# A change to a kernel

A Trainium2 kernel in raw Bass. Each change is traced through the code before it is run; then its result is given, and at the end why.

## The inputs

From the reference program:

~~~python
kernel_name = 'mk_perceiver_d1_seqx_r2_905a87'
~~~

The reference program's inputs, by name, type and shape:

~~~text
x: float32 [16, 128, 512]
ctx_1024: float32 [16, 2048, 512]
L0_xattn_w_cq: float32 [512]
L0_xattn_b_cq: float32 []
L0_xattn_w_c: float32 [512]
L0_xattn_b_c: float32 []
L0_xattn_w_q: float32 [512]
L0_xattn_b_q: float32 []
L0_xattn_W_l: float32 [512, 2048]
L0_xattn_b_l: float32 [512]
L0_attn_Wq: float32 [512, 512]
L0_attn_Wk: float32 [512, 512]
L0_attn_Wv: float32 [512, 512]
L0_ffn_Wg: float32 [512, 32]
L0_ffn_W1: float32 [32, 512, 256]
L0_ffn_W2: float32 [32, 256, 512]
L0_ffn_W3: float32 [32, 512, 256]
L0_ffn_Ws1: float32 [512, 512]
L0_ffn_Ws2: float32 [512, 512]
L0_ffn_Ws3: float32 [512, 512]
~~~

## The kernel

This version passes the check below. Parts that the changes do not touch are left out, as marked.

~~~python
from contextlib import ExitStack
import concourse.bass as bass
from concourse import mybir
ALU = mybir.AluOpType
ACT = mybir.ActivationFunctionType
AX = mybir.AxisListType
F32 = mybir.dt.float32
F32R = mybir.dt.float32r
I32 = mybir.dt.int32
U32 = mybir.dt.uint32
MAX_OVER_PARTITIONS = bass.bass_isa.ReduceOp.max
P = 128
B = 16
D = 512
KD = D // P
CTX = 2048
BANK = 512
EPS = 1e-5
class Tally:
    def __init__(self, sem, per, credit=0):
        self.sem, self.per, self.credit = sem, per, credit
    def value(self, batch, k):
        return batch * self.per + (self.credit + k)
# ... lines 24 to 30 left out
    def sb(self, name, shape, dt=F32):
        return self.stack.enter_context(self.nc.sbuf_tensor(f"{self.phase}_{name}", shape, dt))
# ... lines 33 to 36 left out
    def tally(self, name, per, credit=0):
        return Tally(self.sem(name), per, credit)
def product(nc, out, stationary, moving, first, last):
    (sh, sl), (mh, ml) = stationary, moving
    nc.tensor.matmul(out, sh, mh, start=first, stop=False)
    nc.tensor.matmul(out, sh, ml, start=False, stop=False)
    return nc.tensor.matmul(out, sl, mh, start=False, stop=last)
def cross_attention(nc, x, ctx_rows, ctx_cols, w_cq, w_c, w_q, b_cq, b_c, b_q, W_lT, b_l, ident_in, x1_out):
    QC = CTX // BANK
# ... lines 46 to 53 left out
    with ExitStack() as stack:
# ... lines 55 to 57 left out
        ident = m.sb("ident", [P, P])
# ... lines 59 to 85 left out
        neg_max = m.sb("neg_max", [P, 1])
        probs = m.sb("probs", [P, CTX])
# ... lines 88 to 106 left out
        turn = [m.ps("turn0", [P, BANK]), m.ps("turn1", [P, BANK])]
# ... lines 108 to 130 left out
        scored = m.tally("scored", QC, QC)
        max_done = m.tally("max_done", QC + 1)
        tok_max_done = m.tally("tok_max_done", 1)
        all_max_done = m.tally("all_max_done", 1)
        exp_done = m.tally("exp_done", QC)
        tok_exp_done = m.tally("tok_exp_done", 1)
        sum_steps = m.tally("sum_steps", 2, 1)
        probs_turned = m.tally("probs_turned", QC, 1)
# ... lines 139 to 279 left out
        def _(act):
# ... lines 281 to 290 left out
            def exps(b):
# ... lines 292 to 294 left out
                for q in range(QC):
                    nc.scalar.activation(probs[:, q * BANK:(q + 1) * BANK], scores[:, q, :], ACT.Exp,
                                         bias=neg_max[:], accum_out=chunk_sum[:, q:q + 1]).then_inc(exp_done.sem, 1)
# ... lines 298 to 391 left out
        def _(dve):
            V = nc.vector
            def low(out, raw, hi):
                return V.tensor_tensor(out, raw, hi.bitcast(F32), ALU.subtract)
# ... lines 396 to 409 left out
            def norm(b, r):
                dve.wait_ge(rstd_steps.sem, rstd_steps.value(b, 2))
                V.tensor_scalar(c[:], x_in[:, r, :], mean_var[:, 0:1], rstd[:], ALU.subtract, ALU.mult).then_inc(norm_steps.sem, 1)
                dve.wait_ge(norm_steps.sem, norm_steps.value(b, 3))
                V.tensor_tensor_reduce(out=cw[:], in0=c[:], in1=w_c_rows[:], scale=1.0, scalar=0.0,
                                       op0=ALU.mult, op1=ALU.add, accum_out=row_dot[:]).then_inc(norm_steps.sem, 1)
            def normed_weighted(b):
                dve.wait_ge(cT_done.sem, cT_done.value(b, 1))
                dve.wait_ge(norm_steps.sem, norm_steps.value(b, 4))
                for k in range(KD):
                    V.tensor_scalar(cw[:, k * P:(k + 1) * P], cT[:, k * P:(k + 1) * P], w_cq_col[:, k:k + 1],
                                    w_q_col[:, k:k + 1], ALU.mult, ALU.add).then_inc(cw_done.sem, 1)
            def normed_weighted_low(b):
                dve.wait_ge(cw_hi_done.sem, cw_hi_done.value(b, 1))
                low(cw_lo[:], cw[:], cw_hi[:]).then_inc(cw_lo_done.sem, 1)
            def chunk_maximum(b, q):
                dve.wait_ge(scored.sem, scored.value(b, q + 1))
                V.reduce_max(chunk_max[:, q:q + 1], scores[:, q, :], AX.X).then_inc(max_done.sem, 1)
            def row_maximum(b):
                dve.wait_ge(max_done.sem, max_done.value(b, QC))
                V.tensor_reduce(neg_max[:], chunk_max[:], AX.X, ALU.max, negate=True).then_inc(max_done.sem, 1)
                dve.wait_ge(max_done.sem, max_done.value(b, QC + 1))
                V.tensor_scalar(tok_max[:], row_dot[:], neg_max[:], bias_sum[:], ALU.subtract, ALU.add).then_inc(tok_max_done.sem, 1)
            def probsT_low(b, g):
                dve.wait_ge(probsT_hi_done.sem, probsT_hi_done.value(b, g + 1))
                low(probsT_lo[:, g % 2, :], turn[g % 2][:] if g < 3 else turn[0][:], probsT_hi[:, g % 2, :]).then_inc(probsT_lo_done.sem, 1)
            def sums(b):
                dve.wait_ge(exp_done.sem, exp_done.value(b, QC))
                V.reduce_sum(row_sum[:], chunk_sum[:], AX.X).then_inc(sum_steps.sem, 1)
# ... lines 439 to 441 left out
            def token_part(b):
# ... lines 443 to 445 left out
                V.tensor_scalar(q2c[:], q2c_ps, tok_inv[:], None, ALU.mult).then_inc(q2c_steps.sem, 1)
                dve.wait_ge(q2c_steps.sem, q2c_steps.value(b, 2))
                for k in range(KD):
                    V.tensor_scalar(cq2c[:, k * P:(k + 1) * P], cT[:, k * P:(k + 1) * P], q2c[:, k:k + 1],
                                    None, ALU.mult).then_inc(q2c_steps.sem, 1)
# ... lines 451 to 453 left out
            V.reduce_sum(bias_sum[:], biases[:], AX.X).then_inc(bias_done, 1)
# ... lines 455 to 460 left out
            def weight_low_part(w):
                dve.wait_ge(weight_hi, w + 1)
                V.tensor_tensor(wl_lo[:, w * NJ:(w + 1) * NJ, :].rearrange("p j d -> p (j d)"), raw[:, w % RAW, :],
                                wl_hi[:, w * NJ:(w + 1) * NJ, :].rearrange("p j d -> p (j d)").bitcast(F32),
                                ALU.subtract).then_inc(weight_lo, 1)
# ... lines 466 to 482 left out
            def step(b, r, i, more):
# ... lines 484 to 511 left out
                V.tensor_tensor(cc2q[:], turn[1][:], cT_held[:], ALU.mult).then_inc(cc2q_done.sem, 1)
                low(c2qT_lo[:], turn[1][:], c2qT_hi[:]).then_inc(c2qT_lo_done.sem, 1)
# ... lines 514 to 516 left out
                low(cc2q_lo[:], cc2q[:], cc2q_hi[:]).then_inc(cc2q_lo_done.sem, 1)
# ... lines 518 to 531 left out
        def _(pe):
            def turn_normed(b):
                pe.wait_ge(norm_steps.sem, norm_steps.value(b, 3))
                pe.wait_ge(probsT_lo_done.sem, probsT_lo_done.value(b, -2))
                for k in range(KD):
                    last = nc.tensor.transpose(turn[1][:, k * P:(k + 1) * P], c[:, k * P:(k + 1) * P], ident[:])
                last.then_inc(c_turned.sem, 1)
            def score(b, q):
                for k in range(KD):
                    u = 2 * q + k // KH
                    if k % KH == 0:
                        pe.wait_ge(lo_done.sem, lo_done.value(b, u + 1))
                    ks = slice(k * P, (k + 1) * P)
                    last = product(nc, scores[:, q, :], (cw_hi[:, ks], cw_lo[:, ks]),
                                   (ctx_hi[:, u, k % KH, :], ctx_lo[:, u, k % KH, :]), k == 0, k == KD - 1)
                last.then_inc(scored.sem, 1)
            def turn_probs(b, g):
                pe.wait_ge(exp_done.sem, exp_done.value(b, g + 1))
                if g == 0:
                    pe.wait_ge(probsT_lo_done.sem, probsT_lo_done.value(b, 0))
                elif g == 1:
                    pe.wait_ge(cc2q_done.sem, cc2q_done.value(b, 0))
                    pe.wait_ge(c2qT_lo_done.sem, c2qT_lo_done.value(b, 0))
                    pe.wait_ge(cT_done.sem, cT_done.value(b, 1))
                else:
                    pe.wait_ge(probsT_lo_done.sem, probsT_lo_done.value(b, g - 1 if g == 2 else 3))
                to = turn[g % 2] if g < 3 else turn[0]
                for t in range(4):
                    h, j = 2 * g + t // NJ, t % NJ
                    last = nc.tensor.transpose(to[:, t * P:(t + 1) * P],
                                               probs[:, h * NJ * P + j:(h + 1) * NJ * P:NJ], ident[:])
                last.then_inc(probs_turned.sem, 1)
# ... lines 564 to 580 left out
            def sum_tokens(b):
                pe.wait_ge(tok_exp_done.sem, tok_exp_done.value(b, 1))
                pe.wait_ge(exp_done.sem, exp_done.value(b, QC))
# ... lines 584 to 594 left out
            def step(b, more):
# ... lines 596 to 623 left out
                if more:
                    score(b + 1, 2)
                    score(b + 1, 3)
# ... lines 627 to 633 left out
H = 16
HD = D // H
# ... lines 636 to 638 left out
G = 4
# ... lines 640 to 651 left out
NBLOCKS = 56
TURNS = NBLOCKS // ROWS
def self_attention_and_routing(nc, x1_in, W_qkT, W_vT, W_g, W_s13, W_s2, ident_in, before_in, normed_out, acc_out,
# ... lines 655 to 661 stand in the diff
        wqk = [m.sb("wqk_hi", [P, KD, 2 * D], F32R), m.sb("wqk_lo", [P, KD, 2 * D], F32R)]
        wv = [m.sb("wv_hi", [P, KD, D], F32R), m.sb("wv_lo", [P, KD, D], F32R)]
        ws13 = [m.sb("ws13_hi", [P, KD, 2 * D], F32R), m.sb("ws13_lo", [P, KD, 2 * D], F32R)]
# ... lines 665 to 667 left out
        ident = m.sb("ident", [P, P])
        before = m.sb("before", [P, P])
# ... lines 670 to 673 left out
        xnT_hi = m.sb("xnT_hi", [P, KD, G * P], F32R)
        xnT_lo = m.sb("xnT_lo", [P, KD, G * P], F32R)
        stats = m.sb("stats", [P, 6])
# ... lines 677 to 687 stand in the diff
        hT = m.sb("hT", [P, G * P])
        hT_hi = m.sb("hT_hi", [P, CF, G * P], F32R)
        hT_lo = m.sb("hT_lo", [P, CF, G * P], F32R)
# ... lines 691 to 712 left out
        scatter_to = m.sb("scatter_to", [P, G * TOPK], I32)
        tokens_f = m.sb("tokens_f", [P, G])
        pair = m.sb("pair", [P, G * TOPK, 2], I32)
# ... lines 716 to 723 stand in the diff
        const_landed = m.sem("const_landed")
        setup = m.sem("setup")
        cleared = m.sem("cleared")
        NW = 6
        w_landed = [m.sem("w_landed0"), m.sem("w_landed1")]
        w_hi = m.sem("w_hi")
        w_lo = m.sem("w_lo")
        x_landed = m.tally("x_landed", 16)
        x_moved = m.tally("x_moved", G, 1)
        norm_steps = m.tally("norm_steps", 3 * 2 * G)
        rstd_steps = m.tally("rstd_steps", 2 * 2 * G)
        turned = m.tally("turned", 2 * G, 1)
        xnT_hi_done = m.tally("xnT_hi_done", 2 * G)
# ... lines 737 to 752 stand in the diff
        mixed_done = m.tally("mixed_done", G, 1)
        mix_steps = m.tally("mix_steps", 6 * G, 1)
# ... lines 755 to 763 left out
        down_done = m.tally("down_done", G, 1)
# ... lines 765 to 772 left out
        zeroed = m.sem("zeroed")
        block = stack.enter_context(nc.Block())
# ... lines 775 to 784 stand in the diff
                  (flat(W_vT), wv, slice(0, KD)),
                  (flat(W_s13[:, :half, :]), ws13, slice(0, half)), (flat(W_s13[:, half:, :]), ws13, slice(half, KD)),
                  (flat(W_s2), ws2, slice(0, CF))]
        @block.sync
        def _(sp):
            grant(sp, normed_stored[0], normed_stored[1], acc_stored[0], acc_stored[1])
            sp.dma_start(x[:], x1_in[0:G].rearrange("b p d -> p b d")).then_inc(x_landed.sem, 16)
            for dst, src in ((ident[:], ident_in), (before[:], before_in), (wg_raw[:], W_g)):
# ... lines 793 to 803 left out
            for n, (src, _, _) in enumerate(pieces):
                if n >= 2:
                    sp.wait_ge(w_lo, n)
                sp.dma_start(stage[n % 2], src).then_inc(w_landed[n % 2], 16)
            def step(g, more):
                for j in range(G):
                    if more and j == G - 1:
                        sp.wait_ge(probs_turned.sem, probs_turned.value(g, 4 * G))
# ... lines 812 to 824 left out
        def _(pool):
# ... lines 826 to 830 left out
            for j in range(G):
                nc.gpsimd.memset(v[:, j, :, HD:VW], 1.0)
# ... lines 833 to 838 left out
            pool.nop(nofuse=True)
# ... lines 840 to 842 left out
            def inverse_spread(g, n):
                pool.wait_ge(norm_steps.sem, norm_steps.value(g, 3 * n + 2))
                pool.nop(nofuse=True)
                nc.gpsimd.tensor_tensor(var_eps[:], mean_var[:, 1:2], eps_pow[:, 0:1], ALU.add).then_inc(rstd_steps.sem, 1)
# ... lines 847 to 878 stand in the diff
                for j in range(G):
                    for k in range(TOPK):
# ... lines 881 to 885 left out
                pool.nop(nofuse=True)
# ... lines 887 to 891 left out
        def _(act):
            def copy(out, src):
                return nc.scalar.activation(out, src, ACT.Copy)
            grant(act, probsT_read, hT_hi_done, x_moved)
            def normed_high(g, n):
                j = n % G
                act.wait_ge(turned.sem, turned.value(g, n + 1))
                if n < G:
                    act.wait_ge(up_done.sem, up_done.value(g, 0))
# ... lines 901 to 926 stand in the diff
                    act.wait_ge(mixed_done.sem, mixed_done.value(g, j))
                    copy(probsT[:, q * 4:q * 4 + 4, :], turn[q % 2][:].rearrange("p (h t) -> p h t", h=4)).then_inc(probsT_read.sem, 1)
            act.wait_ge(const_landed, 16 * 3)
            copy(flat(wg[0][:]), flat(wg_raw[:])).then_inc(w_hi, 1)
            def weight_high(n):
                _, (hi, _), ks = pieces[n]
                act.wait_ge(w_landed[n % 2], 16 * (n // 2 + 1))
                copy(flat(hi[:, ks, :]), stage[n % 2]).then_inc(w_hi, 1)
# ... lines 935 to 940 left out
            for n in range(2, NW):
                weight_high(n)
            def move_x(g, j):
                act.wait_ge(x_landed.sem, x_landed.value(g + 1, 16))
                act.wait_ge(acc_done.sem, acc_done.value(g, j + 1))
                copy(x[:, j, :], x_next[:, j, :]).then_inc(x_moved.sem, 1)
            def logits_out(g):
                act.wait_ge(logitsT_done.sem, logitsT_done.value(g, 1))
                act.wait_ge(logits_done.sem, logits_done.value(g, 0))
                copy(logitsT[:], work[1][0:E, :]).then_inc(logitsT_read.sem, 1)
            def shared_gate(g, c):
                act.wait_ge(up_done.sem, up_done.value(g, c + 1))
                act.wait_ge(h_steps.sem, h_steps.value(g, 2 * c - 1))
                nc.scalar.activation(gate[:], S[:, 2 * (c % 2), :], ACT.Tanh, scale=0.5).then_inc(gate_done.sem, 1)
                act.wait_ge(h_steps.sem, h_steps.value(g, 2 * c + 2))
                act.wait_ge(down_done.sem, down_done.value(g, 0))
# ... lines 957 to 971 stand in the diff
                        normed_high(g, G + j - 1)
                normed_high(g, 2 * G - 1)
# ... lines 974 to 976 left out
                nc.scalar.activation(shifted[:], shifted[:], ACT.Exp).then_inc(route_exp_done.sem, 1)
                nc.scalar.activation(top_shifted[:], top_shifted[:], ACT.Exp).then_inc(route_exp_done.sem, 1)
# ... lines 979 to 991 left out
        def _(dve):
            V = nc.vector
            grant(dve, xnT_lo_done, h_steps, route_steps, hT_lo_done, acc_done, mix_steps)
            def low(out, raw, hi):
                return V.tensor_tensor(out, raw, hi.bitcast(F32), ALU.subtract)
            def norm(g, n, x=x):
# ... lines 998 to 1004 left out
                dve.nop(nofuse=True)
# ... lines 1006 to 1010 left out
                V.tensor_scalar(xn[:, 2 * (n // G) + j % 2, :], x[:, j, :], mean_var[:, 0:1], rstd[:], ALU.subtract, ALU.mult)\
                    .then_inc(norm_steps.sem, 1)
            def normed_low(g, n):
                j = n % G
# ... lines 1015 to 1043 stand in the diff
                for w in range(2):
                    hs = slice(w * 8, w * 8 + 8)
                    o = work[w][:, 0:8 * VW].rearrange("p (h n) -> p h n", n=VW)
                    mw = mixed[:, w * 256:(w + 1) * 256].rearrange("p (h n) -> p h n", n=HD)
                    V.reciprocal(head_inv[:, hs], o[:, :, HD:VW].rearrange("p h n -> p (h n)")).then_inc(mix_steps.sem, 1)
                    dve.wait_ge(mix_steps.sem, mix_steps.value(g, k0 + 3 * w + 1))
                    V.tensor_tensor(mw, o[:, :, 0:HD], head_inv[:, hs].unsqueeze(2).to_broadcast([P, 8, HD]), ALU.mult).then_inc(mix_steps.sem, 1)
# ... lines 1051 to 1055 left out
            def weight_low(n):
                _, (hi, lo), ks = pieces[n]
                dve.wait_ge(w_hi, n + 2)
                low(flat(lo[:, ks, :]), stage[n % 2], flat(hi[:, ks, :])).then_inc(w_lo, 1)
            norm(0, 0)
            dve.wait_ge(w_hi, 1)
            low(flat(wg[1][:]), flat(wg_raw[:]), flat(wg[0][:])).then_inc(w_lo, 1)
# ... lines 1063 to 1073 left out
            def choose(g):
                dve.wait_ge(logits_done.sem, logits_done.value(g, 1))
                dve.wait_ge(route_steps.sem, route_steps.value(g, 0))
                V.tensor_copy(logits[:], work[0][:, 0:G * E].rearrange("p (j e) -> p j e", e=E)).then_inc(logits_steps.sem, 1)
# ... lines 1078 to 1087 left out
                V.tensor_tensor(shifted[:], logits[:], top[:, :, 0:1].to_broadcast([P, G, E]), ALU.subtract).then_inc(route_steps.sem, 1)
                V.tensor_tensor(top_shifted[:], top[:, :, 0:TOPK], top[:, :, 0:1].to_broadcast([P, G, TOPK]), ALU.subtract).then_inc(route_steps.sem, 1)
                dve.wait_ge(route_steps.sem, route_steps.value(g, 11))
                V.tensor_tensor(one_hot[:], iota_e[:].unsqueeze(1).unsqueeze(1).to_broadcast([P, G, TOPK, E]),
                                     expert[:].unsqueeze(3).to_broadcast([P, G, TOPK, E]), ALU.is_equal).then_inc(route_steps.sem, 1)
                dve.wait_ge(route_steps.sem, route_steps.value(g, 12))
                V.tensor_reduce(taken[:], one_hot[:].rearrange("p j k e -> p j e k"), AX.X, ALU.add).then_inc(route_steps.sem, 1)
            def place(g):
                dve.wait_ge(route_exp_done.sem, route_exp_done.value(g, 2))
                V.reduce_sum(exp_sum[:], shifted[:], AX.X).then_inc(route_steps.sem, 1)
# ... lines 1098 to 1100 left out
                V.tensor_tensor(ranked[:], one_hot[:], work[1][:, 0:G * E].rearrange("p (j e) -> p j e", e=E).unsqueeze(2)
                                     .to_broadcast([P, G, TOPK, E]), ALU.mult).then_inc(route_steps.sem, 1)
                V.tensor_reduce(group_taken[:], taken[:].rearrange("p j e -> p e j"), AX.X, ALU.add).then_inc(route_steps.sem, 1)
                dve.wait_ge(route_steps.sem, route_steps.value(g, 17))
                V.tensor_tensor(counted[:], counted[:], group_taken[:], ALU.add).then_inc(route_steps.sem, 1)
                V.reduce_sum(rank[:], ranked[:].rearrange("p j k e -> p (j k) e"), AX.X).then_inc(route_steps.sem, 1)
                dve.wait_ge(route_steps.sem, route_steps.value(g, 19))
                dve.wait_ge(scatter_over.sem, scatter_over.value(g, 0))
                V.tensor_scalar(dropped[:], rank[:], float(CAP), float(DROPPED), ALU.is_ge, ALU.mult).then_inc(route_steps.sem, 1)
                V.tensor_scalar(second[:], rank[:], float(P), float(1 - STATIC * P), ALU.is_ge, ALU.mult).then_inc(route_steps.sem, 1)
                V.tensor_single_scalar(beyond[:], rank[:], float(KEPT), ALU.is_ge).then_inc(route_steps.sem, 1)
                V.tensor_tensor(pair[:, :, 1].bitcast(F32).rearrange("p (j k) -> p j k", k=TOPK), top_shifted[:],
                                exp_inv[:].unsqueeze(2).to_broadcast([P, G, TOPK]), ALU.mult).then_inc(route_steps.sem, 1)
                V.tensor_copy(pair[:, :, 0].rearrange("p (j k) -> p j k", k=TOPK), tokens_f[:].unsqueeze(2).to_broadcast([P, G, TOPK])).then_inc(route_steps.sem, 1)
                of_pair = expert[:].rearrange("p j k -> p (j k)")
                V.scalar_tensor_tensor(far[:], of_pair, float(FAR_EACH), rank[:], ALU.mult, ALU.add).then_inc(route_steps.sem, 1)
                dve.wait_ge(route_steps.sem, route_steps.value(g, 25))
                V.scalar_tensor_tensor(near[:], rank[:], float(STATIC), second[:], ALU.mult, ALU.add).then_inc(route_steps.sem, 1)
                dve.wait_ge(route_steps.sem, route_steps.value(g, 26))
                V.scalar_tensor_tensor(near[:], of_pair, 2.0, near[:], ALU.mult, ALU.add).then_inc(route_steps.sem, 1)
                dve.wait_ge(route_steps.sem, route_steps.value(g, 27))
                V.tensor_tensor(far[:], far[:], near[:], ALU.subtract).then_inc(route_steps.sem, 1)
                V.tensor_tensor(near[:], near[:], dropped[:], ALU.add).then_inc(route_steps.sem, 1)
                dve.wait_ge(route_steps.sem, route_steps.value(g, 29))
                V.scalar_tensor_tensor(far[:], far[:], float(FAR - KEPT), beyond[:], ALU.add, ALU.mult).then_inc(route_steps.sem, 1)
                dve.wait_ge(route_steps.sem, route_steps.value(g, 30))
                V.tensor_tensor(scatter_to[:], near[:], far[:], ALU.add).then_inc(route_steps.sem, 1)
                V.tensor_single_scalar(tokens_f[:], tokens_f[:], float(G * P), ALU.add).then_inc(route_steps.sem, 1)
            def shared_inner(g, c):
# ... lines 1130 to 1132 left out
                V.scalar_tensor_tensor(hT[:], gate[:], 1.0, S[:, 2 * (c % 2), :], ALU.add, ALU.mult).then_inc(h_steps.sem, 1)
                dve.wait_ge(h_steps.sem, h_steps.value(g, 2 * c + 1))
                V.scalar_tensor_tensor(hT[:], hT[:], 0.5, S[:, 2 * (c % 2) + 1, :], ALU.mult, ALU.mult).then_inc(h_steps.sem, 1)
                dve.wait_ge(hT_hi_done.sem, hT_hi_done.value(g, c + 1))
                low(hT_lo[:, c, :], hT[:], hT_hi[:, c, :]).then_inc(hT_lo_done.sem, 1)
            def shared_out(g, j):
                dve.wait_ge(down_done.sem, down_done.value(g, j + 1))
                if j == 0:
                    dve.wait_ge(zeroed, 16 * 7)
                dve.wait_ge(acc_stored[j % 2].sem, acc_stored[j % 2].value(g, 16 * (j // 2)))
                V.tensor_tensor(acc[:, j % 2, :], work[j % 2][:], x[:, j, :], ALU.add).then_inc(acc_done.sem, 1)
# ... lines 1144 to 1167 stand in the diff
                    norm(g, G + j)
                normed_low(g, 2 * G - 2)
                normed_low(g, 2 * G - 1)
# ... lines 1171 to 1197 left out
        def _(pe):
            grant(pe, up_done, scored, mixed_done, down_done, turned, probs_turned, logits_done)
            def turn_normed(g, n):
                j = n % G
                pe.wait_ge(norm_steps.sem, norm_steps.value(g, 3 * n + 3))
                pe.wait_ge(xnT_lo_done.sem, xnT_lo_done.value(g, n - 1))
                if n >= G:
                    pe.wait_ge(probsT_read.sem, probsT_read.value(g, 4 * (min(j + 1, G - 1) + 1)))
                for k in range(KD):
                    last = nc.tensor.transpose(turn[n % 2][:, k * P:(k + 1) * P], xn[:, 2 * (n // G) + j % 2, k * P:(k + 1) * P], ident[:])
                last.then_inc(turned.sem, 1)
            def tokens_of(j):
                return slice(j * P, (j + 1) * P)
            def project_qk(g, c):
# ... lines 1212 to 1218 stand in the diff
                                   (xnT_hi[:, k, :], xnT_lo[:, k, :]), k == 0, k == KD - 1)
                last.then_inc(qk_done.sem, 1)
            def from_tokens(out, j, a, w, ks, first=True):
                for k in range(ks):
                    last = product(nc, out, (a[0][:, k, tokens_of(j)], a[1][:, k, tokens_of(j)]), (w[0][:, k, :], w[1][:, k, :]), k == 0, k == ks - 1)
                return last
            def project_v(g, n):
# ... lines 1226 to 1249 stand in the diff
                pe.wait_ge(mix_steps.sem, mix_steps.value(g, 6 * j))
                for h in range(H):
                    last = nc.tensor.matmul(work[h // 8][:, (h % 8) * VW:(h % 8 + 1) * VW], probsT[:, h, :], v[:, j, h, :], start=True, stop=True)
                last.then_inc(mixed_done.sem, 1)
            def gate_logits(g):
                pe.wait_ge(mix_steps.sem, mix_steps.value(g, 6 * G))
                for k in range(KD):
                    last = product(nc, work[1][0:E, :], (wg[0][:, k, :], wg[1][:, k, :]), (xnT_hi[:, k, :], xnT_lo[:, k, :]), k == 0, k == KD - 1)
                last.then_inc(logitsT_done.sem, 1)
            def turn_logits(g):
                pe.wait_ge(logitsT_read.sem, logitsT_read.value(g, 1))
                pe.nop(nofuse=True)
                for j in range(G):
                    last = nc.tensor.transpose(work[0][:, j * E:(j + 1) * E], logitsT[:, tokens_of(j)], ident[0:E, 0:E])
                last.then_inc(logits_done.sem, 1)
            def rank_pairs(g):
                pe.wait_ge(route_steps.sem, route_steps.value(g, R_TAKEN))
                for j in range(G):
                    out = work[1][:, j * E:(j + 1) * E]
                    nc.tensor.matmul(out, before[:], taken[:, j, :], start=True, stop=False)
                    for i in range(j):
                        nc.tensor.matmul(out, ones[:], taken[:, i, :], start=False, stop=False)
                    last = nc.tensor.matmul(out, ones[:], counted[:], start=False, stop=True)
# ... lines 1273 to 1279 stand in the diff
                    cs = slice((part * CF + c) * P, (part * CF + c + 1) * P)
                    for k in range(KD):
                        last = product(nc, S[:, 2 * (c % 2) + part, :], (ws13[0][:, k, cs], ws13[1][:, k, cs]),
                                       (xnT_hi[:, k, :], xnT_lo[:, k, :]), k == 0, k == KD - 1)
                last.then_inc(up_done.sem, 1)
            def shared_down(g, j):
# ... lines 1286 to 1292 left out
                from_tokens(work[j % 2][:], j, (hT_hi, hT_lo), ws2, CF).then_inc(down_done.sem, 1)
            def step(g, more):
                pe.wait_ge(xnT_lo_done.sem, xnT_lo_done.value(g, G))
                pe.wait_ge(w_lo, 3)
                for c in range(CQ):
                    project_qk(g, c)
# ... lines 1299 to 1316 stand in the diff
                gate_logits(g)
                shared_up(g, 0)
# ... lines 1319 to 1323 left out
                if more:
                    turn_normed(g + 1, 0)
                    turn_normed(g + 1, 1)
                shared_down(g, 0)
                if more:
                    turn_normed(g + 1, 2)
                shared_down(g, 1)
                if more:
                    turn_normed(g + 1, 3)
# ... lines 1333 to 1336 left out
            for n in range(G):
                turn_normed(0, n)
# ... lines 1339 to 1343 left out
def experts(nc, normed, pair_of_slot, W_expert, expert_count, ident_in, before_in, out):
# ... lines 1345 to 1349 left out
    with ExitStack() as stack:
# ... lines 1351 to 1366 left out
        ident = m.sb("ident", [P, P])
        before = m.sb("before", [P, P])
# ... lines 1369 to 1385 left out
        turn = [m.ps("turn0", [P, BANK]), m.ps("turn1", [P, BANK])]
# ... lines 1387 to 1414 left out
        down_done = m.tally("down_done", 1, 4)
# ... lines 1416 to 1426 left out
        def _(sp):
            sp.dma_start(near_pair[:].rearrange("p n two -> p (n two)"), pair_of_slot[0:FAR].rearrange("(p n) two -> p (n two)", p=P)).then_inc(near_landed, 16)
            sp.dma_start(ident[:], ident_in).then_inc(const_landed, 16)
# ... lines 1430 to 1434 left out
            def fetch_pair(n, u):
                rows = pair_of_slot[bass.ds(table_row(n), P), :]
                sp.dma_start(far_pair[:, u, :], rows).then_inc(pair_landed[u], 16)
# ... lines 1438 to 1520 left out
        def _(act):
            def high(out, src):
                return nc.scalar.activation(out, src, ACT.Copy)
            def x_high(j, u):
                act.wait_ge(turned.sem, turned.value(j, 1))
                act.wait_ge(up_done.sem, up_done.value(j, -1))
                high(xT_hi[:, u % 2], turn[u % 2][:].rearrange("p (k n) -> p k n", k=KD)).then_inc(xT_hi_done.sem, 1)
# ... lines 1528 to 1532 left out
            def w2_high(v, s, last):
                if last is not None:
                    act.wait_ge(down_done.sem, down_done.value(last, 1))
                high(w2_hi[:, s % 2].rearrange("p k n -> p (k n)"), w_raw[:, s, W13:W13 + W2]).then_inc(w2_hi_done.sem, 1)
            def gate_of(j, u):
                act.wait_ge(up_done.sem, up_done.value(j, 1))
                act.wait_ge(h_steps.sem, h_steps.value(j, -2))
                nc.scalar.activation(gate[:, u % 2, :], up[u % 2][:, 0:HE], ACT.Tanh, scale=0.5).then_inc(gate_done.sem, 1)
            def h_high(j, u):
                act.wait_ge(h_turned.sem, h_turned.value(j, 1))
                act.wait_ge(down_done.sem, down_done.value(j, -1))
                high(hT_hi[:, u % 2, :], h_turn[u % 2][:, 0:HE]).then_inc(hT_hi_done.sem, 1)
            def y_out(j, u, weight, freed):
                act.wait_ge(down_done.sem, down_done.value(j, 1))
                if freed is not None:
                    act.wait_ge(added, freed)
                nc.scalar.activation(y[:, u, :], down[u % 2][:], ACT.Copy, scale=weight).then_inc(y_done.sem, 1)
# ... lines 1550 to 1602 left out
        def _(dve):
# ... lines 1604 to 1610 left out
            V.reduce_sum(blocks[:], over[:], AX.X).then_inc(table_steps, 1)
# ... lines 1612 to 1616 left out
            V.scalar_tensor_tensor(first_row[:], first_block[:], -float(P), expert_row[:], ALU.mult, ALU.add).then_inc(table_steps, 1)
# ... lines 1618 to 1630 left out
            def low(out, raw, hi):
                return V.tensor_tensor(out, raw, hi.bitcast(F32), ALU.subtract)
# ... lines 1633 to 1761 left out
def build(nc, x, ctx_rows, ctx_cols, w_cq, w_c, w_q, b_cq, b_c, b_q, W_lT, b_l, W_qkT, W_vT, W_g, W_s13, W_s2, W_expert,
# ... lines 1763 to 1765 left out
    pair_of_slot = nc.dram_tensor("pair_of_slot", (SLOTS, 2), I32).ap()
# ... lines 1767 to 1811 left out
~~~

## The check

Each version is built for the chip and then run in the instruction-level simulator with its race detector on. The run must end, and the outputs must be finite and agree with the reference within bounds. A version can fail by a data race, a semaphore race, a deadlock, NaN or inf, wrong values, a read of memory that it has not written, or a refusal by the build. The simulator fills memory that was never written with NaN and refuses most reads of bytes that still belong to an earlier tile.

## Change 1, to the kernel above

~~~diff
--- before.py
+++ after.py
@@ -655,7 +655,6 @@
                                pair_of_slot, expert_count):
     CQ = 2 * D // P
     CF = 512 // P
-    V_ORDER = [(n + G - 1) % G for n in range(G)]
     VW = HD + 1
     with ExitStack() as stack:
         m = Memory(nc, stack, "sa")
@@ -677,11 +676,12 @@
         mean_var = m.sb("mean_var", [P, 2])
         var_eps = m.sb("var_eps", [P, 1])
         rstd = m.sb("rstd", [P, 1])
-        qkT = m.sb("qkT", [P, CQ, G * P])
+        q_hi = m.sb("q_hi", [P, CQ // 2, G * P], F32R)
+        q_lo = m.sb("q_lo", [P, CQ // 2, G * P], F32R)
         v = m.sb("v", [P, G, H, VW])
         probs = m.sb("probs", [P, H, P])
         probsT = m.sb("probsT", [P, H, P])
-        head_max = m.sb("head_max", [P, H])
+        neg_max = m.sb("neg_max", [P, H])
         head_inv = m.sb("head_inv", [P, H])
         mixed = m.sb("mixed", [P, D])
         gate = m.sb("gate", [P, G * P])
@@ -716,8 +716,8 @@
         zeros = acc[:, 0, :]
         empty_far = acc[:, 1, :].bitcast(I32).rearrange("p (n two) -> p n two", two=2)
         empty_near = m.sb("empty_near", [P, STATIC, 2], I32)
-        q_hi, q_lo = xnT_hi[:, :, (G - 1) * P:G * P], xnT_lo[:, :, (G - 1) * P:G * P]
         k_hi, k_lo = hT_hi, hT_lo
+        SCALE = float(D) ** -0.5
         S = m.ps("scores", [P, 4, BANK])
         turn = [m.ps("turn0", [P, BANK]), m.ps("turn1", [P, BANK])]
         work = [m.ps("work0", [P, BANK]), m.ps("work1", [P, BANK])]
@@ -737,16 +737,12 @@
         xnT_lo_done = m.tally("xnT_lo_done", 2 * G, 2 * G)
         normed_stored = [m.tally("normed_stored0", 16 * G // 2, 1), m.tally("normed_stored1", 16 * G // 2, 1)]
         qk_done = m.tally("qk_done", CQ)
-        qk_read = m.tally("qk_read", CQ)
         v_done = m.tally("v_done", G)
         v_read = m.tally("v_read", G)
         scored = m.tally("scored", 4 * G, 1)
-        k_zeroed = m.tally("k_zeroed", 2)
-        qk_hi_done = m.tally("qk_hi_done", 5 * G)
-        k_lo_done = m.tally("k_lo_done", 2 * G)
-        qk_lo_done = m.tally("qk_lo_done", 3 * G)
+        qk_hi_done = m.tally("qk_hi_done", CQ)
+        qk_lo_done = m.tally("qk_lo_done", CQ)
         max_done = m.tally("max_done", 4 * G)
-        shift_done = m.tally("shift_done", 4 * G)
         exp_done = m.tally("exp_done", 4 * G)
         probs_turned = m.tally("probs_turned", 4 * G, 4)
         probsT_read = m.tally("probsT_read", 4 * G, 4 * G)
@@ -775,10 +771,6 @@
         stage = [probs[:].rearrange("p h n -> p (h n)"), probsT[:].rearrange("p h n -> p (h n)")]
         half = KD // 2
         x_next = stage[0].rearrange("p (j d) -> p j d", j=G)
-        def k_block(t, r):
-            return t[r * HD:(r + 1) * HD, :, r * P:(r + 1) * P]
-        def k_raw(j, r):
-            return qkT[r * HD:(r + 1) * HD, CQ // 2:CQ, j * P:(j + 1) * P]
         def flat(ap):
             return ap.rearrange("p k n -> p (k n)")
         pieces = [(flat(W_qkT[:, :half, :]), wqk, slice(0, half)), (flat(W_qkT[:, half:, :]), wqk, slice(half, KD)),
@@ -847,32 +839,14 @@
                 pool.wait_ge(rstd_steps.sem, rstd_steps.value(g, 2 * n + 1))
                 pool.nop(nofuse=True)
                 nc.gpsimd.tensor_tensor(rstd[:], var_eps[:], eps_pow[:, 1:2], ALU.pow).then_inc(rstd_steps.sem, 1)
-            def zero_k(g):
-                pool.wait_ge(down_done.sem, down_done.value(g, 0))
-                pool.nop(nofuse=True)
-                for t in (k_hi, k_lo):
-                    nc.gpsimd.memset(t[:].bitcast(F32), 0.0).then_inc(k_zeroed.sem, 1)
-            def k_low(g, j):
-                for r in range(2):
-                    pool.wait_ge(qk_hi_done.sem, qk_hi_done.value(g, 5 * j + r + 1))
-                    pool.nop(nofuse=True)
-                    nc.gpsimd.tensor_tensor(k_block(k_lo, r), k_raw(j, r), k_block(k_hi, r).bitcast(F32), ALU.subtract).then_inc(k_lo_done.sem, 1)
-                    pool.wait_ge(k_lo_done.sem, k_lo_done.value(g, 2 * j + r + 1))
-                    pool.nop(nofuse=True)
-            zero_k(0)
             for n in range(G):
                 inverse_spread(0, n)
             def step(g, more):
-                k_low(g, 0)
-                k_low(g, 1)
                 for j in range(G):
-                    if j + 2 < G:
-                        k_low(g, j + 2)
                     inverse_spread(g, G + j)
                 if more:
                     for n in range(G):
                         inverse_spread(g + 1, n)
-                    zero_k(g + 1)
                 pool.wait_ge(zeroed, 16 * 7)
                 pool.wait_ge(route_steps.sem, route_steps.value(g, ROUTE_STEPS))
                 pool.nop(nofuse=True)
@@ -901,26 +875,26 @@
                 else:
                     act.wait_ge(v_done.sem, v_done.value(g, G))
                 copy(xnT_hi[:, :, j * P:(j + 1) * P], turn[n % 2][:].rearrange("p (k t) -> p k t", k=KD)).then_inc(xnT_hi_done.sem, 1)
-            def project_out(g, c):
+            def projected_high(g, c):
                 act.wait_ge(qk_done.sem, qk_done.value(g, c + 1))
                 if c == 0:
                     act.wait_ge(scored.sem, scored.value(g, 0))
-                copy(qkT[:, c, :], S[:, c % 4, :]).then_inc(qk_read.sem, 1)
-            def score_operands_high(g, j):
-                act.wait_ge(scored.sem, scored.value(g, 4 * j))
-                act.wait_ge(qk_read.sem, qk_read.value(g, CQ))
+                if c < CQ // 2:
+                    nc.scalar.activation(q_hi[:, c, :], S[:, c, :], ACT.Copy, scale=SCALE).then_inc(qk_hi_done.sem, 1)
+                else:
+                    if c == CQ // 2:
+                        act.wait_ge(down_done.sem, down_done.value(g, 0))
+                    copy(k_hi[:, c - CQ // 2, :], S[:, c - CQ // 2, :]).then_inc(qk_hi_done.sem, 1)
+            def attend(g, j):
                 if j == 0:
-                    act.wait_ge(k_zeroed.sem, k_zeroed.value(g, 2))
-                for r in range(4):
-                    copy(k_block(k_hi, r), k_raw(j, r)).then_inc(qk_hi_done.sem, 1)
-                if j == 0:
-                    act.wait_ge(v_done.sem, v_done.value(g, 1))
-                copy(q_hi, qkT[:, 0:CQ // 2, j * P:(j + 1) * P]).then_inc(qk_hi_done.sem, 1)
-            def attend(g, j):
+                    act.wait_ge(x_moved.sem, x_moved.value(g, 0))
                 for c in range(4):
-                    act.wait_ge(shift_done.sem, shift_done.value(g, 4 * j + c + 1))
-                    four = probs[:, 4 * c:4 * c + 4, :]
-                    nc.scalar.activation(four, four, ACT.Exp, scale=float(D) ** -0.5).then_inc(exp_done.sem, 1)
+                    act.wait_ge(max_done.sem, max_done.value(g, 4 * j + c + 1))
+                    act.wait_ge(probs_turned.sem, probs_turned.value(g, 4 * (j - 1) + c + 1))
+                    for r in range(4):
+                        h = 4 * c + r
+                        last = nc.scalar.activation(probs[:, h, :], S[:, c, r * P:(r + 1) * P], ACT.Exp, bias=neg_max[:, h:h + 1])
+                    last.then_inc(exp_done.sem, 1)
             def probsT_out(g, j):
                 for q in range(4):
                     act.wait_ge(probs_turned.sem, probs_turned.value(g, 4 * j + q + 1))
@@ -957,15 +931,11 @@
                 copy(hT_hi[:, c, :], hT[:]).then_inc(hT_hi_done.sem, 1)
             def step(g, more):
                 for c in range(CQ):
-                    project_out(g, c)
-                score_operands_high(g, 0)
-                score_operands_high(g, 1)
+                    projected_high(g, c)
+                act.wait_ge(w_lo, NW + 1)
                 attend(g, 0)
-                act.wait_ge(w_lo, NW + 1)
                 for j in range(G):
                     probsT_out(g, j)
-                    if j + 2 < G:
-                        score_operands_high(g, j + 2)
                     if j + 1 < G:
                         attend(g, j + 1)
                     if j:
@@ -1015,29 +985,18 @@
                 dve.wait_ge(xnT_hi_done.sem, xnT_hi_done.value(g, n + 1))
                 low(xnT_lo[:, :, j * P:(j + 1) * P], turn[n % 2][:].rearrange("p (k t) -> p k t", k=KD),
                     xnT_hi[:, :, j * P:(j + 1) * P]).then_inc(xnT_lo_done.sem, 1)
-            def maximum_and_shift(g, j):
-                def maximum(c):
+            def maximum(g, j):
+                for c in range(4):
                     dve.wait_ge(scored.sem, scored.value(g, 4 * j + c + 1))
-                    V.reduce_max(head_max[:, 4 * c:4 * c + 4], S[:, c, :].rearrange("p (r n) -> p r n", n=P), AX.X).then_inc(max_done.sem, 1)
-                def shift(c):
-                    heads = slice(4 * c, 4 * c + 4)
-                    dve.wait_ge(max_done.sem, max_done.value(g, 4 * j + c + 1))
-                    if j == 0 and c == 0:
-                        dve.wait_ge(x_moved.sem, x_moved.value(g, 0))
-                    dve.wait_ge(probs_turned.sem, probs_turned.value(g, 4 * (j - 1) + c + 1))
-                    V.tensor_tensor(probs[:, heads, :], S[:, c, :].rearrange("p (r n) -> p r n", n=P),
-                                    head_max[:, heads].unsqueeze(2).to_broadcast([P, 4, P]), ALU.subtract).then_inc(shift_done.sem, 1)
-                maximum(0)
-                for c in range(4):
-                    if c < 3:
-                        maximum(c + 1)
-                    shift(c)
-            def score_operands_low(g, j):
-                for r in range(2, 4):
-                    dve.wait_ge(qk_hi_done.sem, qk_hi_done.value(g, 5 * j + r + 1))
-                    low(k_block(k_lo, r), k_raw(j, r), k_block(k_hi, r)).then_inc(qk_lo_done.sem, 1)
-                dve.wait_ge(qk_hi_done.sem, qk_hi_done.value(g, 5 * j + 5))
-                low(q_lo, qkT[:, 0:CQ // 2, j * P:(j + 1) * P], q_hi).then_inc(qk_lo_done.sem, 1)
+                    V.tensor_reduce(neg_max[:, 4 * c:4 * c + 4], S[:, c, :].rearrange("p (r n) -> p r n", n=P), AX.X, ALU.max,
+                                    negate=True).then_inc(max_done.sem, 1)
+            def projected_low(g, c):
+                dve.wait_ge(qk_hi_done.sem, qk_hi_done.value(g, c + 1))
+                if c < CQ // 2:
+                    V.scalar_tensor_tensor(q_lo[:, c, :], S[:, c, :], SCALE, q_hi[:, c, :].bitcast(F32), ALU.mult, ALU.subtract)\
+                        .then_inc(qk_lo_done.sem, 1)
+                else:
+                    low(k_lo[:, c - CQ // 2, :], S[:, c - CQ // 2, :], k_hi[:, c - CQ // 2, :]).then_inc(qk_lo_done.sem, 1)
             def mix_out(g, j):
                 dve.wait_ge(mixed_done.sem, mixed_done.value(g, j + 1))
                 k0 = 6 * j
@@ -1144,24 +1103,21 @@
             def v_out(g, n):
                 dve.wait_ge(v_done.sem, v_done.value(g, n + 1))
                 dve.wait_ge(mixed_done.sem, mixed_done.value(g, 0))
-                V.tensor_copy(v[:, V_ORDER[n], :, 0:HD], work[n % 2][:].rearrange("p (h n) -> p h n", n=HD)).then_inc(v_read.sem, 1)
+                V.tensor_copy(v[:, n, :, 0:HD], work[n % 2][:].rearrange("p (h n) -> p h n", n=HD)).then_inc(v_read.sem, 1)
             def step(g, more):
-                score_operands_low(g, 0)
+                for c in range(CQ):
+                    projected_low(g, c)
                 v_out(g, 0)
                 v_out(g, 1)
-                maximum_and_shift(g, 0)
-                score_operands_low(g, 1)
+                maximum(g, 0)
                 v_out(g, 2)
                 v_out(g, 3)
-                maximum_and_shift(g, 1)
-                score_operands_low(g, 2)
+                maximum(g, 1)
                 mix_out(g, 0)
                 norm(g, G)
                 for j in range(1, G):
                     if j + 1 < G:
-                        maximum_and_shift(g, j + 1)
-                    if j + 2 < G:
-                        score_operands_low(g, j + 2)
+                        maximum(g, j + 1)
                     mix_out(g, j)
                     if j + 1 < G:
                         normed_low(g, G + j - 1)
@@ -1212,7 +1168,7 @@
                 if c < 4:
                     pe.wait_ge(h_steps.sem, h_steps.value(g, 0))
                 else:
-                    pe.wait_ge(qk_read.sem, qk_read.value(g, c - 3))
+                    pe.wait_ge(qk_lo_done.sem, qk_lo_done.value(g, c - 3))
                 for k in range(KD):
                     cs = slice(c * P, (c + 1) * P)
                     last = product(nc, S[:, c % 4, :], (wqk[0][:, k, cs], wqk[1][:, k, cs]),
@@ -1226,24 +1182,25 @@
                 pe.wait_ge(acc_done.sem, acc_done.value(g, 0))
                 if n >= 2:
                     pe.wait_ge(v_read.sem, v_read.value(g, n - 1))
-                from_tokens(work[n % 2][:], V_ORDER[n], (xnT_hi, xnT_lo), wv, KD).then_inc(v_done.sem, 1)
-            def score(g, j):
-                pe.wait_ge(k_lo_done.sem, k_lo_done.value(g, 2 * j + 2))
-                pe.wait_ge(qk_lo_done.sem, qk_lo_done.value(g, 3 * j + 3))
-                pe.wait_ge(qk_read.sem, qk_read.value(g, CQ))
-                for c in range(CQ // 2):
-                    if j:
-                        pe.wait_ge(shift_done.sem, shift_done.value(g, 4 * (j - 1) + c + 1))
-                    product(nc, S[:, c, :], (q_hi[:, c, :], q_lo[:, c, :]), (k_hi[:, c, :], k_lo[:, c, :]), True, True)\
-                        .then_inc(scored.sem, 1)
-            def turn_probs(g, j):
-                pe.wait_ge(xnT_lo_done.sem, xnT_lo_done.value(g, G if j == 0 else G + max(0, j - 1)))
-                for q in range(4):
-                    pe.wait_ge(exp_done.sem, exp_done.value(g, 4 * j + q + 1))
-                    pe.wait_ge(probsT_read.sem, probsT_read.value(g, 4 * j + q - 1))
-                    for t in range(4):
-                        last = nc.tensor.transpose(turn[q % 2][:, t * P:(t + 1) * P], probs[:, 4 * q + t, :], ident[:])
-                    last.then_inc(probs_turned.sem, 1)
+                from_tokens(work[n % 2][:], n, (xnT_hi, xnT_lo), wv, KD).then_inc(v_done.sem, 1)
+            def score(g, j, c):
+                if j == 0:
+                    pe.wait_ge(qk_lo_done.sem, qk_lo_done.value(g, CQ))
+                else:
+                    pe.wait_ge(exp_done.sem, exp_done.value(g, 4 * (j - 1) + c + 1))
+                for r in range(4):
+                    rows = slice(r * HD, (r + 1) * HD)
+                    last = product(nc, S[:, c, r * P:(r + 1) * P], (q_hi[rows, c, tokens_of(j)], q_lo[rows, c, tokens_of(j)]),
+                                   (k_hi[rows, c, tokens_of(j)], k_lo[rows, c, tokens_of(j)]), True, True)
+                last.then_inc(scored.sem, 1)
+            def turn_probs(g, j, q):
+                if q == 0:
+                    pe.wait_ge(xnT_lo_done.sem, xnT_lo_done.value(g, G if j == 0 else G + max(0, j - 1)))
+                pe.wait_ge(exp_done.sem, exp_done.value(g, 4 * j + q + 1))
+                pe.wait_ge(probsT_read.sem, probsT_read.value(g, 4 * j + q - 1))
+                for t in range(4):
+                    last = nc.tensor.transpose(turn[q % 2][:, t * P:(t + 1) * P], probs[:, 4 * q + t, :], ident[:])
+                last.then_inc(probs_turned.sem, 1)
             def mix(g, j):
                 pe.wait_ge(probsT_read.sem, probsT_read.value(g, 4 * j + 4))
                 pe.wait_ge(v_read.sem, v_read.value(g, G))
@@ -1273,7 +1230,7 @@
                 last.then_inc(ranks_done.sem, 1)
             def shared_up(g, c):
                 if c < 2:
-                    pe.wait_ge(shift_done.sem, shift_done.value(g, 4 * G))
+                    pe.wait_ge(exp_done.sem, exp_done.value(g, 4 * G))
                 else:
                     pe.wait_ge(h_steps.sem, h_steps.value(g, 2 * (c - 1)))
                 for part in range(2):
@@ -1299,18 +1256,18 @@
                 pe.wait_ge(w_lo, 4)
                 project_v(g, 0)
                 project_v(g, 1)
-                score(g, 0)
+                for c in range(4):
+                    score(g, 0, c)
                 project_v(g, 2)
                 project_v(g, 3)
-                score(g, 1)
-                turn_probs(g, 0)
-                mix(g, 0)
-                for j in range(1, G):
-                    if j + 1 < G:
-                        score(g, j + 1)
-                    turn_probs(g, j)
+                for j in range(G):
+                    for q in range(4):
+                        if j + 1 < G:
+                            score(g, j + 1, q)
+                        turn_probs(g, j, q)
                     mix(g, j)
-                    turn_normed(g, G + j - 1)
+                    if j:
+                        turn_normed(g, G + j - 1)
                 turn_normed(g, 2 * G - 1)
                 pe.wait_ge(xnT_lo_done.sem, xnT_lo_done.value(g, 2 * G))
                 pe.wait_ge(w_lo, NW + 1)
~~~

### Trace

1. Hunks in order.
   - V_ORDER goes; value blocks run 0..3.
   - `qkT` is replaced by `q_hi`, `q_lo`, each [128, 4, 512] F32R; `head_max` becomes `neg_max`.
   - q no longer aliases xnT; `SCALE` is added. k_hi and k_lo still alias hT_hi and hT_lo.
   - Tallies qk_read, k_zeroed, k_lo_done and shift_done go; qk_hi_done and qk_lo_done now count CQ.
   - k_block and k_raw go. Pool loses zero_k and k_low.
   - ACT: `projected_high` replaces project_out and the operand copies; `attend` reads S with a bias; the w_lo wait moves before `attend(g, 0)`.
   - DVE: negated maxima, `projected_low`, new step order.
   - PE: project_qk waits on qk_lo_done; `score` works per bank c with 32-row slices; `turn_probs` per q; shared_up waits on exp_done.

2. Space and shapes. D = 512, H = 16, HD = 32, CQ = 8, G = 4. qkT took 8*512*4 = 16384 bytes per partition, and the two q tiles take 2*4*512*4 = 16384. There is no growth. k_hi is [128, CF = 4, 512], and c - 4 runs 0..3. The shapes fit.

3. Projection banks. Does S[:, c % 4] get overwritten before both halves are read? For c = 4, PE waits on `qk_lo_done.value(g, 1)`, which DVE raises after reading S[:, 0]. DVE itself waited on `qk_hi_done.value(g, 1)`, raised by ACT's read of the same bank. For c = 7 the count is 4. PE, ACT and DVE therefore take each bank in turn, and the last score wait, `qk_lo_done.value(g, CQ)`, covers banks 0..3 for k.

4. q_hi for group g is written after `scored.value(g, 0)`, which with credit 1 and per 16 is every score of earlier groups. DVE's k_lo follows qk_hi_done and inherits both. The removed zeroing leaves no gap, since all 4x512 columns are written. Later hT_hi writes follow up_done, whose matmuls are issued after all scores, and matmuls complete in program order.

5. Arithmetic. q_hi = SCALE*S rounded, and q_lo = S*SCALE - q_hi, with one PSUM input and one SBUF input, which VectorE allows. Exp then uses no scale and bias = -max of the scaled score. The old form was exp(scale*(s - max)), so the values agree.

6. neg_max and probs. Could maximum(g, 1) overwrite neg_max[:, 0:4] while Exp reads it? It waits for scored count 5, and that score waited on `exp_done.value(g, 1)`; the group's last Exp carries that increment, and ScalarE's queue is strict FIFO. probs chunk c waits on `probs_turned.value(g, 4 * (j - 1) + c + 1)`: with credit 4 this is c+1 at g = 0, j = 0, which the grant meets. The x_next alias is covered by x_moved, and the staging use by w_lo reaching 7. shared_up waits for all 16 exps before rewriting S.

7. The moved w_lo wait. Could ACT waiting for 7 before attend block the weight work? ACT's own loop `for n in range(2, NW)` precedes step. The DVE loop over weight_low lies in left-out lines; no weight_low stands in the printed DVE step body, so no cycle is visible.

8. Deadlock by hand. PE j = 0 issues score(1,0), needing exp_done 1, then turn_probs(0,0), up to score(1,3) and turn_probs(0,3). ACT runs attend(0), then probsT_out(0), which feeds probsT_read for q = 2, 3. DVE runs maximum(0), v_out 2 and 3, maximum(1), mix_out(0). At j = 1, score(2,0) needs exp_done 5, from attend(1), which needs max_done 5, already available. turn_probs(1,2) needs probsT_read 5, from probsT_out(1). At j = 2, turn_probs(2,0) needs xnT_lo_done G+1, from normed_low(G), fed by turn_normed(G) at the end of j = 1 and normed_high(G) after attend(2); attend(2) needs max_done 9..12, whose scores were issued in j = 1. At j = 3 no score is issued and G+2 is reached likewise. It proceeds.

9. xnT. Blocks for n >= G are written after `v_done.value(g, G)`, so value projections in identity order finish first. With q out of xnT there is no other new reader. v block n is written by v_out(n) and read after v_read G.

10. The new score operands. `rows = slice(r * HD, (r + 1) * HD)` gives partitions 0-31, 32-63, 64-95 and 96-127 for both stationary and moving. These starts are legal row positions. The output is `S[:, c, r * P:(r + 1) * P]`: 128 partitions, columns 0-127, 128-255, 256-383, 384-511, all inside bank c (512 fp32 = 2 KiB).

11. Does anything keep the four heads apart on TensorE? Three matmuls of r = 0 are followed at once by three of r = 1, with only `last.then_inc(scored.sem, 1)` after r = 3. The Trainium skill's TensorE page says small-K matmuls at distinct row groups run concurrently, starting about 4 ns apart; ordered starts and ends do not separate their streaming. Its PSUM page says different row tiles may not access one PSUM bank at the same time, that software must synchronise them, and that such writes into one bank and quadrant raise PSUM_COLLISION at four or more fp32 columns. Here 128 columns in all four quadrants overlap. Disjoint columns do not help, since the bank is the unit.

12. Could it close? A wait between r and r+1 would do it, but none is printed. In the old score, full 128-row operands with a zero-filled block-diagonal k gave one row position per bank. That is what the removed zero_k and k_block supplied. Every j and c repeats the pattern, first at score(0, 0, 0). The four `start=True` flags alone would be harmless in order, since each head's group ends before the next begins.

13. Weighing. The semaphores, aliasing, values and space hold on the printed lines. The one fault is TensorE's writes from four row tiles into one PSUM bank with nothing ordering them, met on the first score of the first group. The expected failure is a data race, as a PSUM bank conflict. The remaining doubt is whether the detector models overlap between row tiles.

Verdict before the run: it fails with a data race (chance of passing: 27 in 100).

### Result

The version failed with a data race.

~~~text
PsumBankConflict: PSUM bank conflict (core 0): PE WRITE(sa_scores) and the earlier PE WRITE(sa_scores) both use PSUM bank 0, partitions 0-31, and nothing orders them: the earlier instruction is PE instruction #2907 and engine PE is only synchronized with PE instructions through #2880. PSUM collision: two Tensor Engine matmuls from different row tiles (stationary operands at SBUF partitions 0 and 32, tiling mode 32x128) write the same PSUM bank quadrant (partitions 0-127 and 0-127) without ordering. The PE array runs different row tiles of one tiling mode concurrently; on trn2 this is NRT error 1004 (PSUM_COLLISION) at 4 or more fp32 columns per matmul and silently wrong sums at 1-2 columns.
Prior Instruction I-3968 :  PE Matmult out=[dt.float32@sa_scores_set:[[2048, 128], [1, 128]]] in=[dt.float32r@sa_hT_hi_set:[[2048, 32], [1, 128]], dt.float32r@sa_q_lo_set:[[2048, 32], [1, 128]]] start_tensor_calc=False stop_tensor_calc=True tile_size=(32, 128) tile_position=(0, 0) 
Current Instruction I-3969 :  PE Matmult out=[dt.float32@sa_scores_set+128:[[2048, 128], [1, 128]]] in=[dt.float32r@sa_hT_hi_set+65536:[[2048, 32], [1, 128]], dt.float32r@sa_q_hi_set+65536:[[2048, 32], [1, 128]]] start_tensor_calc=True stop_tensor_calc=False tile_size=(32, 128) tile_position=(32, 0) 
~~~

## Trying a fix

Step 11 found this: #2907 and I-3969 are its unordered pair, row positions 0 and 32, in bank 0 of `sa_scores`. A repair must give each bank one row tile; regrouping heads in `score`, with `mix` following, does so and keeps every per-bank wait.

~~~diff
--- before.py
+++ after.py
@@ -1190,7 +1190,7 @@
                     pe.wait_ge(exp_done.sem, exp_done.value(g, 4 * (j - 1) + c + 1))
                 for r in range(4):
-                    rows = slice(r * HD, (r + 1) * HD)
-                    last = product(nc, S[:, c, r * P:(r + 1) * P], (q_hi[rows, c, tokens_of(j)], q_lo[rows, c, tokens_of(j)]),
-                                   (k_hi[rows, c, tokens_of(j)], k_lo[rows, c, tokens_of(j)]), True, True)
+                    rows = slice(c * HD, (c + 1) * HD)
+                    last = product(nc, S[:, c, r * P:(r + 1) * P], (q_hi[rows, r, tokens_of(j)], q_lo[rows, r, tokens_of(j)]),
+                                   (k_hi[rows, r, tokens_of(j)], k_lo[rows, r, tokens_of(j)]), True, True)
                 last.then_inc(scored.sem, 1)
             def turn_probs(g, j, q):
@@ -1207,5 +1207,5 @@
                 pe.wait_ge(mix_steps.sem, mix_steps.value(g, 6 * j))
                 for h in range(H):
-                    last = nc.tensor.matmul(work[h // 8][:, (h % 8) * VW:(h % 8 + 1) * VW], probsT[:, h, :], v[:, j, h, :], start=True, stop=True)
+                    last = nc.tensor.matmul(work[h // 8][:, (h % 8) * VW:(h % 8 + 1) * VW], probsT[:, 4 * (h % 4) + h // 4, :], v[:, j, h, :], start=True, stop=True)
                 last.then_inc(mixed_done.sem, 1)
             def gate_logits(g):
~~~

Bank c now receives scores only from row position 32*c, so neighbouring row tiles use different banks. Slot 4*c + r holds head 4*r + c, and `mix` reads slot 4*(h % 4) + h // 4, its inverse. Maxima, exponentials and transposes stay in slot order; no count or size changes. The new risk is a wrong head permutation, which the arithmetic excludes. A second fault that the first hid remains possible, but the printed waits speak for a pass. Chance of passing: 85 in 100.

The patched version passed the check.

The run confirms that one row tile per bank and the inverse slot order in `mix` satisfy the detector and the value bounds; the patched version was not run on a chip. The patch cures the fault without an added wait. The try's "A repair must give each bank one row tile" was too strict: ordering the row tiles that write one bank, as with step 12's wait, also meets the rule. The two hunks were tested only together: the one in `score` removes the conflict, and the one in `mix` keeps each head's probabilities with its own values.

## Why change 1 failed

The deciding rule stands in the Trainium skill's PSUM page: different row tiles of one tiling mode must not write one bank and quadrant without ordering, and disjoint columns do not help. Before the change, `q_hi[:, c, :]` against the zero-filled block-diagonal k used all 128 rows, so each bank was written from one row position.

A chip would be harmed: that page measured error 1004 at 4 or more columns, and these have 128.

The trace in hindsight. Step 11 decided it, and step 12 rightly named the old full-row operands as what had protected the bank. The first result settles step 13's doubt "whether the detector models overlap between row tiles": it does. Step 12's wait between r and r+1 was another repair, and it was not run. Step 7 rested on a left-out DVE loop. The patched version keeps the change's waits, so in the simulator no deadlock or wrong value arose from them.

To carry over. When a change slices matmul operands to 32-partition rows, list the row tile and PSUM bank of consecutive TensorE writes. Two row tiles of one tiling mode in one bank and quadrant need ordering, or each row tile its own bank, even with disjoint columns.
